# A change to a kernel

A Trainium2 kernel in raw Bass. Each change is traced through the code before it is run; then its result is given, and at the end why.

## The inputs

From the reference program:

~~~python
kernel_name = 'mk_vit_tower_d1_tok_img1024_r4_c116bf'
~~~

The reference program's inputs, by name, type and shape:

~~~text
x: float32 [64, 3, 64, 64]
L0_tok_W: float32 [256, 768]
L0_tok_b: float32 [256]
L0_tok_pos_emb: float32 [16, 256]
L0_attn_W_q: float32 [256, 256]
L0_attn_W_dkv: float32 [256, 64]
L0_attn_W_uk: float32 [64, 256]
L0_attn_W_uv: float32 [64, 256]
L0_attn_W_o: float32 [256, 256]
L0_attn_ln_gamma: float32 [64]
L0_attn_ln_beta: float32 [64]
L0_ffn_gate_w: float32 [8, 256]
L0_ffn_gate_bias: float32 [8]
L0_ffn_w1: float32 [8, 256, 256]
L0_ffn_w3: float32 [8, 256, 256]
L0_ffn_w2: float32 [8, 256, 256]
L0_ffn_sw1: float32 [512, 256]
L0_ffn_sw3: float32 [512, 256]
L0_ffn_sw2: float32 [256, 512]
~~~

## The kernel

This version passes the check below. Parts that the changes do not touch are left out, as marked.

~~~python
from contextlib import ExitStack
import numpy as np
import concourse.bass as bass
from concourse import mybir
F32 = mybir.dt.float32
I32 = mybir.dt.int32
ALU = mybir.AluOpType
ACT = mybir.ActivationFunctionType
AX = mybir.AxisListType
P = 128
IMAGES, CH, IMG, PS = 64, 3, 64, 16
NP = IMG // PS
T = NP * NP
D = 256
KD = D // P
FEAT = CH * PS * PS
KF = FEAT // P
HEADS, HD = 16, 16
HALF = 2
HPH = HEADS // HALF
LAT = 64
TOKENS = IMAGES * T
TILES = TOKENS // P
IPT = P // T
QG = 32
IPG = P // QG
GROUPS = IPT // IPG
E, INTER, TOPK = 8, 256, 2
KI = INTER // P
SINTER = 2 * INTER
KS = SINTER // P
SLOT_TILES = TOKENS * TOPK // P + E
EPS = 1e-5
RING = 4
BLOCKS = SLOT_TILES // RING
C_ID = 0
C_TRI = C_ID + P
C_ONE = C_TRI + P
C_CQ = C_ONE + P
C_SQ = C_CQ + HD
C_CK = C_SQ + HD
C_SK = C_CK + HD
C_CAUSAL = C_SK + HD
C_LT = C_CAUSAL + T
C_THR = C_LT + E * E
C_TILE = C_THR + E
C_MHALF = C_TILE + SLOT_TILES
C_HEAD = C_MHALF + 1
C_END = C_HEAD + HPH
R_POS = 0
R_B = R_POS + D
R_GAM = R_B + D
R_BET = R_GAM + LAT
R_BIAS = R_BET + LAT
R_END = R_BIAS + E
def bc(ap, n, at):
    pairs = [list(x) for x in ap.ap]
    shape = list(ap.shape)
    out = ap.unsqueeze(at)
    shape.insert(at, n)
    return out.broadcast_to(shape)
def tile(i, c):
    return 2 * i + c, c % 2, i + c // 2
def exists(g):
    return not isinstance(g, int) or 0 <= g < TILES
def later(n):
    return not isinstance(n, int) or n > 0
def stages(i, c):
    return {name: tile(i, c + ahead) for name, ahead in (("project", 3), ("spread", 2), ("attend", 1), ("close", 0))
            if exists(tile(i, c + ahead)[0])}
def slots(engine, slot):
    for c in range(-3, 1):
        slot(0, c)
    with engine.Fori(0, TILES // 2 - 2) as i:
        slot(i, 1)
        slot(i, 2)
    for c in range(TILES - 3, TILES):
        slot(0, c)
def build(nc, xp, w_emb, w_qd, w_kv, w_o, w_gs, w_s2, w_e13, w_e2, rows, consts, meta0, table0, out):
    ctx = ExitStack()
    with ctx:
        def sb(name, shape, dt=F32):
            return ctx.enter_context(nc.sbuf_tensor(name, shape, dt))
        def sem(name):
            return ctx.enter_context(nc.semaphore(name))
        bank = [ctx.enter_context(nc.psum_tensor(f"bank{i}", [P, 512], F32)) for i in range(8)]
        pj = [bank[0:2], bank[2:4]]
        at = [bank[4:6], bank[6:8]]
        xn_rows = nc.dram_tensor("xn_rows", (TOKENS, D), F32).ap()
        table = nc.dram_tensor("slot_table", (P * SLOT_TILES, 4), I32).ap()
        y_rows = nc.dram_tensor("y_rows", (TOKENS * TOPK + P * SLOT_TILES, D), F32).ap()
        wemb = sb("wemb", [P, KF, D])
# ... lines 93 to 99 left out
        cst = sb("cst", [P, C_END])
        row = sb("row", [P, R_END])
        ident = cst[:, C_ID:C_ID + P]
        xt = [sb(f"xt{u}", [P, KF, P]) for u in (0, 1)]
# ... lines 104 to 120 left out
        vx = [sb(f"vx{u}", [P, HALF * IPT, P]) for u in (0, 1)]
# ... lines 122 to 133 left out
        G = TILES * E
        rt = sb("rt", [P, 8, G])
        r5 = vx[1][:, 0:4, :].rearrange("p a b -> p (a b)")
        r6 = vx[1][:, 4:8, :].rearrange("p a b -> p (a b)")
        isk = sb("isk", [P, TOPK, G])
        sml = sb("sml", [P, 8, E])
# ... lines 140 to 147 left out
        def part(t, r, n):
            flat = t[:].rearrange("p a b c -> p (a b c)") if len(t.shape) == 4 else t[:].rearrange("p a b -> p (a b)")
            return flat[:, r * n:(r + 1) * n]
        xg = [part(vxT[0], r, D) for r in range(RING)]
        ye = [part(vxT[1], r, D) for r in range(RING)]
        xgT, et, eh, ehT = ([part(vx[0], 2 * n + r, D) for r in (0, 1)] for n in range(4))
        yg = [part(kx[r // 2], r % 2, 2 * TOPK * D).rearrange("p (g k d) -> p g k d", g=2, k=TOPK) for r in range(TILES // 2)]
        names = """ld_const ld_emb ld_qd ld_kv ld_o ld_s ld_e ld_init x_in0 x_in1 padded posb_ok
            emb h_ok h_stat h_aggr h_var h_rstd xn_ok xnT_ps xnT_ok qlat
            qc_ok qs_ok qr_ok l_stat l_aggr l_var l_rstd l_norm l_gam lat_ok latT_ps latT_ok qT_ps qT_ok
            k_ps kc_ok ks_ok kr_ok vT_ps vT_ok kT_ps kx_ok vx_ps vx_ok
            s_ps s_mask s_max s_sub s_exp s_sum s_rec pT_ps pT_ok pv_ps on_ok oT_ps oT_ok o_ps h2_ok
            h2_stat h2_aggr h2_var h2_rstd xn2_ok xn2T_ps xn2T_ok xn2T_kept xn2_free0 xn2_free1 g_ps lg_ok
            sh_ps sh_tanh sh_gate sh_ok hsT_ps hsT_ok z_ps acc_ok
            route d_max d_exp cnt_ps routed scattered tab_in et_ok
            gat0 gat1 gat2 gat3 xgT_ps xgT_ok eh_ps e_tanh e_gate eh_ok ehT_ps ehT_ok y_ps y_ok
            sct0 sct1 sct2 sct3 yg0 yg1 yg2 yg3 f_add f_ok out_a out_b""".split()
        s = {n: sem(n) for n in names}
        x_in = (s["x_in0"], s["x_in1"])
        xn2_free = (s["xn2_free0"], s["xn2_free1"])
        gat = [s[f"gat{r}"] for r in range(RING)]
        sct = [s[f"sct{r}"] for r in range(RING)]
        yg_in = [s[f"yg{r}"] for r in range(4)]
        PAIRS = TILES // 2
        steps_of = {"d": 0}
        block = ctx.enter_context(nc.Block())
        def heads(ap):
            return ap.rearrange("p (h j d) -> p h j d", h=HEADS, j=2)
        def by_head(ap):
            return ap.rearrange("p (h e) -> p h e", e=HD)
        @block.sync
        def _(sp):
            sp.dma_start(xt[0][:], xp[0]).then_inc(x_in[0], 16)
            sp.dma_start(cst[:], consts).then_inc(s["ld_const"], 16)
            sp.dma_start(row[:], rows).then_inc(s["ld_const"], 16)
            sp.dma_start(wqd[:], w_qd).then_inc(s["ld_qd"], 16)
            sp.dma_start(wkv[:], w_kv).then_inc(s["ld_kv"], 16)
            def patches(g):
                sp.wait_ge(s["emb"], g - 1)
                sp.dma_start(xt[g % 2][:], xp[g]).then_inc(x_in[g % 2], 16)
            patches(2)
            patches(3)
            sp.dma_start(wo[:], w_o).then_inc(s["ld_o"], 16)
            sp.dma_start(wgs[:], w_gs).then_inc(s["ld_s"], 16)
            sp.dma_start(ws2[:], w_s2).then_inc(s["ld_s"], 16)
            sp.dma_start(table, table0).then_inc(s["ld_init"], 16)
            sp.dma_start(meta[:], meta0).then_inc(s["ld_init"], 16)
            for g in range(TILES):
                if g + 4 < TILES:
                    patches(g + 4)
                sp.wait_ge(s["xn2_ok"], g + 1)
                sp.dma_start(xn_rows[g * P:(g + 1) * P, :], xn2[g % 2][:]).then_inc(xn2_free[g % 2], 16)
            sp.wait_ge(s["scattered"], 16 * TOPK * TILES)
            sp.dma_start(tb[:], table.rearrange("(p j) c -> p j c", p=P)).then_inc(s["tab_in"], 16)
            for r in range(RING):
                sp.wait_ge(sct[r], 16 * BLOCKS)
            y_tok = y_rows[0:TOKENS * TOPK, :].rearrange("(g p k) d -> p g k d", p=P, k=TOPK)
            for r in range(4):
                sp.dma_start(yg[r], y_tok[:, 2 * r:2 * r + 2]).then_inc(yg_in[r], 16)
            for g in range(0, TILES, 2):
                sp.wait_ge(s["f_ok"], g // 2 + 1)
                sp.dma_start(out[g * P:(g + 1) * P, :], acc[:, g, :]).then_inc(s["out_a"], 16)
            sp.wait_ge(s["out_a"], 16 * PAIRS)
            sp.wait_ge(s["out_b"], 16 * PAIRS)
        @block.gpsimd
        def _(pool):
            for u in (0, 1):
                nc.gpsimd.memset(qT[u][:, HALF * P:], 0.0).then_inc(s["padded"], 1)
                nc.gpsimd.memset(lat[u][:, LAT:], 0.0).then_inc(s["padded"], 1)
            for u in (0, 1):
                nc.gpsimd.memset(xn2[u][:, 0:1], 0.0).then_inc(xn2_free[u], 16)
            def rstd(u, g, src, tag):
                pool.wait_ge(s[tag + "_var"], g + 1)
                nc.gpsimd.tensor_tensor(st[u][:, src + 1:src + 2], st[u][:, src:src + 1], cst[:, C_MHALF:C_MHALF + 1],
                                        ALU.pow).then_inc(s[tag + "_rstd"], 1)
            def slot(i, c):
                now = stages(i, c)
                if "project" in now:
                    a, ua, _ = now["project"]
                    rstd(ua, a, 8, "h")
                if "close" in now:
                    o, uo, _ = now["close"]
                    rstd(uo, o, 32, "h2")
                if "project" in now:
                    rstd(ua, a, 20, "l")
            pool.wait_ge(s["ld_const"], 32)
            slots(pool, slot)
            pool.wait_ge(s["routed"], 1)
            pool.wait_ge(s["ld_init"], 32)
            for c in range(TOPK * TILES):
                nc.gpsimd.indirect_dma_start(
                    out=table, out_offset=bass.IndirectOffsetOnAxis(ap=ki[:, 3, c:c + 1], axis=0),
                    in_=meta[:, c, :], in_offset=None).then_inc(s["scattered"], 16)
            pool.wait_ge(s["tab_in"], 16)
            for u in (0, 1):
                pool.wait_ge(xn2_free[u], 16 * (1 + TILES // 2))
            def gather(j):
                nc.gpsimd.indirect_dma_start(
                    out=xg[j % RING], out_offset=None, in_=xn_rows,
                    in_offset=bass.IndirectOffsetOnAxis(ap=tb[:, j, 0:1], axis=0)).then_inc(gat[j % RING], 16)
            def scatter(j):
                pool.wait_ge(s["y_ok"], j + 1)
                nc.gpsimd.indirect_dma_start(
                    out=y_rows, out_offset=bass.IndirectOffsetOnAxis(ap=tb[:, j, 1:2], axis=0),
                    in_=ye[j % RING], in_offset=None).then_inc(sct[j % RING], 16)
            for j in range(RING):
                gather(j)
            for j in range(SLOT_TILES):
                if j + RING < SLOT_TILES:
                    pool.wait_ge(s["xgT_ps"], j + 1)
                    gather(j + RING)
                if j > 0:
                    scatter(j - 1)
            scatter(SLOT_TILES - 1)
        @block.scalar
        def _(act):
            act.dma_start(wemb[:], w_emb).then_inc(s["ld_emb"], 16)
            act.dma_start(xt[1][:], xp[1]).then_inc(x_in[1], 16)
            def copy(dst, src, ready, at, done):
                act.wait_ge(s[ready], at)
                nc.scalar.copy(dst, src).then_inc(s[done], 1)
            def v_blocks(u, g, hds):
                if hds[0] == 0:
                    act.wait_ge(s["padded"], 4)
                    act.wait_ge(s["vT_ps"], g + 1)
                for hd in hds:
                    m = nc.scalar.activation(vxT[u][:, :, hd, :], pj[u][0][:, 0:D].rearrange("p (a k) -> p a k", k=T),
                                             ACT.Copy, scale=cst[:, C_HEAD + hd:C_HEAD + hd + 1])
                if hds[-1] == HPH - 1:
                    m.then_inc(s["vT_ok"], 1)
            def vx_round(u, g, r):
                copy(vx[u][:, 4 * r:4 * r + 4, :].rearrange("p a b -> p (a b)"), pj[u][r % 2][:],
                     "vx_ps", 4 * g + r + 1, "vx_ok")
            def exp(u, g):
                act.wait_ge(s["s_sub"], g + 1)
                nc.scalar.activation(sc[u][:], sc[u][:], ACT.Exp).then_inc(s["s_exp"], 1)
            def pT_copy(u, g):
                copy(pT[u][:], at[u][1][:], "pT_ps", g + 1, "pT_ok")
            def oT_copy(u, g):
                copy(oT[u][:].rearrange("p (i q) -> p i q", q=T), at[u][1][:].rearrange("p (i q) -> p i q", q=QG)[:, :, 0:T],
                     "oT_ps", g + 1, "oT_ok")
            def slot(i, c):
                now = stages(i, c)
                if "spread" in now:
                    k, uk, _ = now["spread"]
                    copy(latT[uk][:], pj[uk][1][0:LAT, 0:P], "latT_ps", k + 1, "latT_ok")
                if "close" in now:
                    o, uo, _ = now["close"]
                    oT_copy(uo, o)
                if "spread" in now:
                    v_blocks(uk, k, (0, 1))
                if "project" in now:
                    a, ua, _ = now["project"]
                    copy(xnT[ua][:], pj[ua][1][:, 0:D], "xnT_ps", a + 1, "xnT_ok")
                if "spread" in now:
                    v_blocks(uk, k, (2, 3))
                if "attend" in now:
                    q, uq, _ = now["attend"]
                    exp(uq, q)
                if "spread" in now:
                    v_blocks(uk, k, (4, 5, 6, 7))
                if "attend" in now:
                    pT_copy(uq, q)
                if "spread" in now:
                    copy(qT[uk][:, 0:D], pj[uk][0][:, 0:D], "qT_ps", k + 1, "qT_ok")
                    vx_round(uk, k, 0)
                if "close" in now:
                    copy(gxT[uo][:], at[uo][1][:, 0:D], "xn2T_ps", o + 1, "xn2T_ok")
                if "spread" in now:
                    vx_round(uk, k, 1)
                if "close" in now:
                    nc.scalar.copy(xn2T[:, o, :], at[uo][1][:, 0:D]).then_inc(s["xn2T_kept"], 1)
                if "spread" in now:
                    vx_round(uk, k, 2)
                    vx_round(uk, k, 3)
            for e in range(E):
                act.dma_start(we13[:, e, :], w_e13[e]).then_inc(s["ld_e"], 16)
                act.dma_start(we2[:, e, :], w_e2[e]).then_inc(s["ld_e"], 16)
            slots(act, slot)
            def shared(g):
                u = g % 2
                act.wait_ge(s["sh_ps"], g + 1)
                nc.scalar.activation(th[u][:], bank[2 * u][:], ACT.Tanh, scale=0.5).then_inc(s["sh_tanh"], 1)
            def shared_T(g):
                copy(hsT[g % 2][:], bank[4 + g % 2][:], "hsT_ps", g + 1, "hsT_ok")
            act.wait_ge(s["d_max"], 1)
            nc.scalar.activation(rt[:, 0, :], rt[:, 0, :], ACT.Exp).then_inc(s["d_exp"], 1)
            shared(0)
# ... lines 336 to 338 left out
            shared_T(TILES - 1)
            def experts(it, first=False, last=False):
                for u in range(RING):
                    j, b = RING * it + u, u % 2
                    if first and u == 0:
                        copy(xgT[0], bank[0][:, 0:D], "xgT_ps", 1, "xgT_ok")
                        copy(xgT[1], bank[1][:, 0:D], "xgT_ps", 2, "xgT_ok")
                        tanh(0, 0)
                    if not (last and u == RING - 1):
                        tanh(j + 1, 1 - b)
                    if not (last and u >= RING - 2):
                        copy(xgT[b], bank[b][:, 0:D], "xgT_ps", j + 3, "xgT_ok")
                    copy(ehT[b], bank[4 + b][:, 0:INTER], "ehT_ps", j + 1, "ehT_ok")
                    if not (first and u == 0):
                        result(it, u - 1)
                if last:
                    result(it, RING - 1)
            def tanh(j, b):
                act.wait_ge(s["eh_ps"], j + 1)
                nc.scalar.activation(et[b], bank[2 + b][:, 0:INTER], ACT.Tanh, scale=0.5).then_inc(s["e_tanh"], 1)
            def result(it, u):
                j, b = RING * it + u, u % 2
                n = it if u >= 0 else it - 1
                if later(n):
                    act.wait_ge(sct[u % RING], 16 * n)
                copy(ye[u % RING], bank[6 + b][:, 0:D], "y_ps", j + 1, "y_ok")
            experts(0, first=True)
            experts(1)
            with act.Fori(2, BLOCKS - 1) as it:
                experts(it)
            experts(BLOCKS - 1, last=True)
            for g in range(1, TILES, 2):
                act.wait_ge(s["f_ok"], g // 2 + 1)
                act.dma_start(out[g * P:(g + 1) * P, :], acc[:, g, :]).then_inc(s["out_b"], 16)
        @block.vector
        def _(dve):
            dve.wait_ge(s["ld_const"], 32)
            nc.vector.tensor_tensor(posb[:], row[:, R_POS:R_POS + D], row[:, R_B:R_B + D], ALU.add).then_inc(s["posb_ok"], 1)
            def stats(u, g, src, col, ready, tag):
                dve.wait_ge(s["posb_ok"], 1)
                dve.wait_ge(s[ready], g + 1)
                nc.vector.bn_stats(st[u][:, col:col + 6], src).then_inc(s[tag + "_stat"], 1)
                dve.wait_ge(s["posb_ok"], 1)
                dve.wait_ge(s[tag + "_stat"], g + 1)
                nc.vector.bn_aggr(st[u][:, col + 6:col + 8], st[u][:, col:col + 6]).then_inc(s[tag + "_aggr"], 1)
                dve.wait_ge(s[tag + "_aggr"], g + 1)
                nc.vector.tensor_scalar(st[u][:, col + 8:col + 9], st[u][:, col + 7:col + 8], EPS, None,
                                        ALU.add).then_inc(s[tag + "_var"], 1)
            def normed(u, g, dst, src, col, tag, done):
                dve.wait_ge(s[tag + "_rstd"], g + 1)
                nc.vector.tensor_scalar(dst, src, st[u][:, col + 6:col + 7], st[u][:, col + 9:col + 10],
                                        ALU.subtract, ALU.mult).then_inc(s[done], 1)
            def embedded(u, g):
                dve.wait_ge(s["emb"], g + 1)
                nc.vector.tensor_tensor(acc[:, g, :], pj[u][0][:, 0:D], posb[:], ALU.add).then_inc(s["h_ok"], 1)
                stats(u, g, acc[:, g, :], 0, "h_ok", "h")
            def latent(u, g):
                normed(u, g, lat[u][:, 0:LAT], pj[u][0][:, D:D + LAT], 12, "l", "l_norm")
                dve.wait_ge(s["l_norm"], g + 1)
                nc.vector.tensor_tensor(latg[u][:], lat[u][:, 0:LAT], row[:, R_GAM:R_GAM + LAT], ALU.mult).then_inc(s["l_gam"], 1)
                dve.wait_ge(s["l_gam"], g + 1)
                nc.vector.tensor_tensor(lat[u][:, 0:LAT], latg[u][:], row[:, R_BET:R_BET + LAT], ALU.add).then_inc(s["lat_ok"], 1)
            def turn(u, ps, dst, col, ok):
                nc.vector.tensor_tensor(by_head(dst[u][:]), by_head(ps), bc(cst[:, col:col + HD], HEADS, 1),
                                        ALU.mult).then_inc(s[ok], 1)
            def turned(u, g, c, sn, r, tag):
                dve.wait_ge(s[tag + "s_ok"], g + 1)
                for j in (0, 1):
                    nc.vector.tensor_tensor(heads(r[u][:])[:, :, j, :], heads(c[u][:])[:, :, j, :],
                                            heads(sn[u][:])[:, :, 1 - j, :], ALU.add).then_inc(s[tag + "r_ok"], 1)
            def rope_q(u, g):
                turn(u, pj[u][0][:, 0:D], qc, C_CQ, "qc_ok")
                turn(u, pj[u][0][:, 0:D], qs, C_SQ, "qs_ok")
                turned(u, g, qc, qs, qr, "q")
            def k_blocks(u, g, hf):
                dve.wait_ge(s["kT_ps"], g + 1)
                kT = pj[u][1][:, hf * P:(hf + 1) * P].rearrange("p (i k) -> p i k", k=T)
                of = bc(bc(cst[:, C_HEAD:C_HEAD + HPH], T, 2), IPT, 1)
                nc.vector.tensor_tensor(kx[u][:, hf * IPT:(hf + 1) * IPT], bc(kT, HPH, 2), of, ALU.mult).then_inc(s["kx_ok"], 1)
            def masked(u, g):
                dve.wait_ge(s["s_ps"], g + 1)
                nc.vector.tensor_tensor(by_head(sc[u][:]), by_head(at[u][0][:]),
                                        bc(cst[:, C_CAUSAL:C_CAUSAL + T], GROUPS * HEADS, 1), ALU.add).then_inc(s["s_mask"], 1)
            def row_max(u, g):
                dve.wait_ge(s["s_mask"], g + 1)
                nc.vector.tensor_reduce(sx[u][:, 0, :], by_head(sc[u][:]), AX.X, ALU.max).then_inc(s["s_max"], 1)
            def less_max(u, g):
                dve.wait_ge(s["s_max"], g + 1)
                nc.vector.tensor_tensor(by_head(sc[u][:]), by_head(sc[u][:]), bc(sx[u][:, 0, :], T, 2),
                                        ALU.subtract).then_inc(s["s_sub"], 1)
            def row_sum(u, g):
                dve.wait_ge(s["s_exp"], g + 1)
                nc.vector.tensor_reduce(sx[u][:, 1, :], by_head(sc[u][:]), AX.X, ALU.add).then_inc(s["s_sum"], 1)
            def row_factor(u, g):
                dve.wait_ge(s["s_sum"], g + 1)
                nc.vector.reciprocal(sx[u][:, 2, :], sx[u][:, 1, :]).then_inc(s["s_rec"], 1)
            def attended(u, g):
                dve.wait_ge(s["s_rec"], g + 1)
                dve.wait_ge(s["pv_ps"], g + 1)
                nc.vector.tensor_tensor(by_head(on[u][:]), by_head(at[u][0][:]), bc(sx[u][:, 2, :], HD, 2), ALU.mult)\
                    .then_inc(s["on_ok"], 1)
            def residual(u, g):
                dve.wait_ge(s["o_ps"], g + 1)
                nc.vector.tensor_tensor(acc[:, g, :], at[u][0][:, 0:D], acc[:, g, :], ALU.add).then_inc(s["h2_ok"], 1)
            def norm2(u, g, n):
                dve.wait_ge(xn2_free[u], 16 * (n + 1))
                normed(u, g, xn2[u][:], acc[:, g, :], 24, "h2", "xn2_ok")
            def logits(u, g):
                dve.wait_ge(s["g_ps"], g + 1)
                nc.vector.tensor_copy(lg[:, g, :], at[u][0][:, 0:E]).then_inc(s["lg_ok"], 1)
            def slot(i, c):
                now = stages(i, c)
                if "close" in now:
                    o, uo, no = now["close"]
                    attended(uo, o)
                if "project" in now:
                    a, ua, _ = now["project"]
                    embedded(ua, a)
                if "attend" in now:
                    q, uq, _ = now["attend"]
                    masked(uq, q)
                if "project" in now:
                    normed(ua, a, xn[ua][:], acc[:, a, :], 0, "h", "xn_ok")
                if "attend" in now:
                    row_max(uq, q)
                if "spread" in now:
                    k, uk, _ = now["spread"]
                    dve.wait_ge(s["k_ps"], k + 1)
                    turn(uk, pj[uk][1][:, 0:D], kc, C_CK, "kc_ok")
                if "attend" in now:
                    less_max(uq, q)
                if "spread" in now:
                    turn(uk, pj[uk][1][:, 0:D], ks, C_SK, "ks_ok")
                if "close" in now:
                    residual(uo, o)
                if "spread" in now:
                    turned(uk, k, kc, ks, kr, "k")
                if "close" in now:
                    stats(uo, o, acc[:, o, :], 24, "h2_ok", "h2")
                if "project" in now:
                    stats(ua, a, pj[ua][0][:, D:D + LAT], 12, "qlat", "l")
                if "attend" in now:
                    row_sum(uq, q)
                if "spread" in now:
                    k_blocks(uk, k, 0)
                if "attend" in now:
                    row_factor(uq, q)
                if "close" in now:
                    norm2(uo, o, no)
                if "project" in now:
                    latent(ua, a)
                if "spread" in now:
                    k_blocks(uk, k, 1)
                if "project" in now:
                    rope_q(ua, a)
                if "close" in now:
                    logits(uo, o)
            dve.wait_ge(s["posb_ok"], 1)
            slots(dve, slot)
            def shared(g):
                u = g % 2
                dve.wait_ge(s["sh_tanh"], g + 1)
                nc.vector.scalar_tensor_tensor(hs[u][:], th[u][:], 1.0, bank[2 * u][:], ALU.add, ALU.mult).then_inc(s["sh_gate"], 1)
                dve.wait_ge(s["sh_gate"], g + 1)
                nc.vector.scalar_tensor_tensor(hs[u][:], hs[u][:], 0.5, bank[2 * u + 1][:], ALU.mult, ALU.mult).then_inc(s["sh_ok"], 1)
            def shared_add(g):
                dve.wait_ge(s["z_ps"], g + 1)
                nc.vector.tensor_tensor(acc[:, g, :], bank[6 + g % 2][:, 0:D], acc[:, g, :], ALU.add).then_inc(s["acc_ok"], 1)
            steps = [0]
            def step(ins):
                steps[0] += 1
                ins.then_inc(s["route"], 1)
                dve.wait_ge(s["route"], steps[0])
            def e3(ap):
                return ap.rearrange("p (g e) -> p g e", e=E)
            dve.wait_ge(s["lg_ok"], TILES)
            dd, pp, ss, rank, slot = (rt[:, n, :] for n in range(5))
            mx, sm, rs = (sml[:, n, :] for n in range(3))
# ... lines 517 to 560 left out
            for n, of in ((0, slot), (1, pp)):
                step(nc.vector.tensor_tensor(kkv, bc(of, TOPK, 1), isk[:], ALU.mult))
                step(nc.vector.tensor_reduce(kv[:, n, :], kk[:].rearrange("p (a e) -> p a e", e=E), AX.X, ALU.add))
            dve.wait_ge(s["ld_init"], 32)
            step(nc.vector.tensor_copy(meta[:].bitcast(F32)[:, :, 2], kv[:, 1, :]))
            step(nc.vector.tensor_copy(ki[:, 0, :], kv[:, 0, :]))
# ... lines 567 to 583 left out
            def experts(it):
                for u in range(RING):
                    j, b = RING * it + u, u % 2
                    hps = bank[2 + b]
                    dve.wait_ge(s["e_tanh"], j + 1)
                    nc.vector.scalar_tensor_tensor(eh[b], et[b], 1.0, hps[:, 0:INTER], ALU.add, ALU.mult).then_inc(s["e_gate"], 1)
                    dve.wait_ge(s["e_gate"], j + 1)
                    nc.vector.scalar_tensor_tensor(eh[b], eh[b], kk[:, bass.ds(j, 1)], hps[:, INTER:2 * INTER],
                                                   ALU.mult, ALU.mult).then_inc(s["eh_ok"], 1)
            with dve.Fori(0, BLOCKS) as it:
                experts(it)
            for r in range(TILES // 2):
# ... lines 596 to 600 left out
                nc.vector.tensor_tensor(a2, a2, sum2, ALU.add).then_inc(s["f_ok"], 1)
        @block.tensor
        def _(pe):
            def product(dst, pairs):
                for n, (a, b) in enumerate(pairs):
                    m = nc.tensor.matmul(dst, a, b, start=n == 0, stop=n == len(pairs) - 1)
                return m
            def transposed(dst, src, blocks, done):
                for b in range(blocks):
                    m = nc.tensor.transpose(dst[:, b * P:(b + 1) * P], src[:, b * P:(b + 1) * P], ident)
                m.then_inc(s[done], 1)
            def blocks_of(t, n):
                return [t[:, k * P:(k + 1) * P] for k in range(n)]
            def embed(u, g, n):
                pe.wait_ge(x_in[u], 16 * (n + 1))
                if later(n):
                    pe.wait_ge(s["vx_ok"], 4 * (g - 1))
                product(pj[u][0][:, 0:D], [(xt[u][:, k, :], wemb[:, k, :]) for k in range(KF)]).then_inc(s["emb"], 1)
            def xn_t(u, g):
                pe.wait_ge(s["xn_ok"], g + 1)
                transposed(pj[u][1], xn[u], KD, "xnT_ps")
            def q_latent(u, g):
                pe.wait_ge(s["xnT_ok"], g + 1)
                product(pj[u][0][:, 0:D + LAT], list(zip(blocks_of(xnT[u], KD), [wqd[:, k, :] for k in range(KD)])))\
                    .then_inc(s["qlat"], 1)
            def latent_t(u, g):
                pe.wait_ge(s["lat_ok"], g + 1)
                nc.tensor.transpose(pj[u][1][:, 0:P], lat[u][:], ident).then_inc(s["latT_ps"], 1)
            def keys(u, g):
                pe.wait_ge(s["latT_ok"], g + 1)
                product(pj[u][1][:, 0:D], [(latT[u][:], wkv[:, 0:D])]).then_inc(s["k_ps"], 1)
            def values_t(u, g):
                pe.wait_ge(s["qs_ok"], g + 1)
                for hf in range(HALF):
                    m = product(pj[u][0][:, hf * P:(hf + 1) * P], [(wkv[:, D + hf * P:D + (hf + 1) * P], latT[u][:])])
                m.then_inc(s["vT_ps"], 1)
            def k_t(u, g):
                pe.wait_ge(s["kr_ok"], 2 * (g + 1))
                transposed(pj[u][1], kr[u], HALF, "kT_ps")
            def q_t(u, g):
                pe.wait_ge(s["qr_ok"], 2 * (g + 1))
                pe.wait_ge(s["vT_ok"], g + 1)
                transposed(pj[u][0], qr[u], HALF, "qT_ps")
            def values(u, g, rounds):
                for r in rounds:
                    if r == 0:
                        pe.wait_ge(s["qT_ok"], g + 1)
                    elif r == 1:
                        pe.wait_ge(s["kx_ok"], 2 * (g + 1))
                    else:
                        pe.wait_ge(s["vx_ok"], 4 * g + r - 1)
                    for q in range(4):
                        m = nc.tensor.transpose(pj[u][r % 2][:, q * P:(q + 1) * P],
                                                vxT[u][:, 4 * r + q].rearrange("p h k -> p (h k)"), ident)
                    m.then_inc(s["vx_ps"], 1)
            def by_image(b, queries, blocks):
                for hf in range(HALF):
                    for gr in range(GROUPS):
                        c = (hf * GROUPS + gr) * P
                        for n in range(IPG):
                            im = gr * IPG + n
                            m = nc.tensor.matmul(b[n * QG:(n + 1) * QG, c:c + P], queries(hf, im), blocks(hf * IPT + im),
                                                 start=True, stop=True, tile_position=(0, n * QG))
                return m
            def scores(u, g, n):
                pe.wait_ge(s["kx_ok"], 2 * (g + 1))
                pe.wait_ge(s["qT_ok"], g + 1)
                if later(n):
                    pe.wait_ge(s["lg_ok"], g - 1)
                by_image(at[u][0], lambda hf, im: qT[u][:, hf * P + im * T:hf * P + im * T + QG],
                         lambda n: kx[u][:, n].rearrange("p h k -> p (h k)")).then_inc(s["s_ps"], 1)
            def exps_t(u, g):
                pe.wait_ge(s["s_exp"], g + 1)
                transposed(at[u][1], sc[u], GROUPS * HALF, "pT_ps")
            def attend(u, g):
                pe.wait_ge(s["pT_ok"], g + 1)
                pe.wait_ge(s["vx_ok"], 4 * g + 4)
                by_image(at[u][0], lambda hf, im: pT[u][:, hf * GROUPS * P + im * QG:hf * GROUPS * P + (im + 1) * QG],
                         lambda n: vx[u][:, n, :]).then_inc(s["pv_ps"], 1)
            def attended_t(u, g):
                pe.wait_ge(s["on_ok"], g + 1)
                transposed(at[u][1], on[u], GROUPS * HALF, "oT_ps")
            def o_proj(u, g):
                pe.wait_ge(s["oT_ok"], g + 1)
                product(at[u][0][:, 0:D], list(zip(blocks_of(oT[u], KD), [wo[:, k, :] for k in range(KD)]))).then_inc(s["o_ps"], 1)
            def xn2_t(u, g):
                pe.wait_ge(s["xn2_ok"], g + 1)
                transposed(at[u][1], xn2[u], KD, "xn2T_ps")
            def gate(u, g):
                pe.wait_ge(s["xn2T_ok"], g + 1)
                product(at[u][0][:, 0:P], list(zip(blocks_of(gxT[u], KD), [wgs[:, k, 0:P] for k in range(KD)]))).then_inc(s["g_ps"], 1)
            def slot(i, c):
                now = stages(i, c)
                if "project" in now:
                    a, ua, na = now["project"]
                    embed(ua, a, na)
                if "spread" in now:
                    k, uk, _ = now["spread"]
                    latent_t(uk, k)
                if "attend" in now:
                    q, uq, nq = now["attend"]
                    scores(uq, q, nq)
                if "spread" in now:
                    keys(uk, k)
                if "close" in now:
                    o, uo, _ = now["close"]
                    attended_t(uo, o)
                if "spread" in now:
                    values_t(uk, k)
                if "project" in now:
                    xn_t(ua, a)
                if "close" in now:
                    o_proj(uo, o)
                if "project" in now:
                    q_latent(ua, a)
                if "attend" in now:
                    exps_t(uq, q)
                if "spread" in now:
                    k_t(uk, k)
                if "attend" in now:
                    attend(uq, q)
                if "spread" in now:
                    q_t(uk, k)
                if "close" in now:
                    xn2_t(uo, o)
                if "spread" in now:
                    values(uk, k, (0, 1))
                if "close" in now:
                    gate(uo, o)
                if "spread" in now:
                    values(uk, k, (2, 3))
                if c == -2:
                    pe.wait_ge(s["ld_o"], 16)
                    pe.wait_ge(s["ld_s"], 32)
            pe.wait_ge(s["ld_const"], 32)
            pe.wait_ge(s["ld_emb"], 16)
            pe.wait_ge(s["ld_qd"], 16)
            pe.wait_ge(s["ld_kv"], 16)
            pe.wait_ge(s["padded"], 4)
            slots(pe, slot)
            def shared_up(g):
                u = g % 2
                if g >= 2:
                    pe.wait_ge(s["sh_ok"], g - 1)
                for n in (0, 1):
                    m = product(bank[2 * u + n][:], [(xn2T[:, g, k * P:(k + 1) * P], wgs[:, k, E + n * SINTER:E + (n + 1) * SINTER])
                                                     for k in range(KD)])
                m.then_inc(s["sh_ps"], 1)
            def shared_t(g):
                pe.wait_ge(s["sh_ok"], g + 1)
                if g >= 2:
                    pe.wait_ge(s["hsT_ok"], g - 1)
                transposed(bank[4 + g % 2], hs[g % 2], KS, "hsT_ps")
            def shared_down(g):
                pe.wait_ge(s["hsT_ok"], g + 1)
                if g >= 2:
                    pe.wait_ge(s["acc_ok"], g - 1)
                if g == 1:
                    pe.wait_ge(s["routed"], 1)
                product(bank[6 + g % 2][:, 0:D], [(hsT[g % 2][:, k * P:(k + 1) * P], ws2[:, k, :]) for k in range(KS)]).then_inc(s["z_ps"], 1)
            pe.wait_ge(s["lg_ok"], TILES)
            pe.wait_ge(s["xn2T_kept"], TILES)
            shared_up(0)
            shared_up(1)
            pe.wait_ge(s["route"], 13)
            product(bank[7][:, 0:G], [(cst[:, C_TRI:C_TRI + P], rt[:, 5, :])])
            product(bank[7][:, G:2 * G], [(cst[:, C_ONE:C_ONE + P], rt[:, 5, :])]).then_inc(s["cnt_ps"], 1)
            shared_t(0)
            for g in range(2, TILES):
# ... lines 770 to 774 left out
            shared_down(TILES - 1)
            pe.wait_ge(s["ld_e"], 32 * E)
            pe.wait_ge(s["et_ok"], 1)
            pe.wait_ge(s["acc_ok"], TILES)
            def gathered(it, u):
                j = RING * it + u
                pe.wait_ge(gat[u % RING], 16 * (it + 1 + u // RING))
                if u >= 2 or later(it):
                    pe.wait_ge(s["xgT_ok"], j - 1)
                transposed(bank[u % 2], xg[u % RING], KD, "xgT_ps")
            def expert(it, u):
                j = RING * it + u
                col = ti[0:1, j:j + 1] if isinstance(j, int) else ti[0:1, bass.ds(j, 1)]
                return pe.value_load(col, min_val=0, max_val=E - 1)
            def up(it, u):
                j, b = RING * it + u, u % 2
                w = we13[:, expert(it, u), :]
                pe.wait_ge(s["xgT_ok"], j + 1)
                product(bank[2 + b][:], [(xgT[b][:, k * P:(k + 1) * P], w[:, k * 2 * INTER:(k + 1) * 2 * INTER]) for k in range(KD)])\
                    .then_inc(s["eh_ps"], 1)
            def hidden(it, u):
                pe.wait_ge(s["eh_ok"], RING * it + u + 1)
                transposed(bank[4 + u % 2], eh[u % 2], KI, "ehT_ps")
            def down(it, u):
                j, b = RING * it + u, u % 2
                w = we2[:, expert(it, u), :]
                pe.wait_ge(s["ehT_ok"], j + 1)
                product(bank[6 + b][:, 0:D], [(ehT[b][:, k * P:(k + 1) * P], w[:, k * D:(k + 1) * D]) for k in range(KI)])\
                    .then_inc(s["y_ps"], 1)
            def experts(it, first=False, last=False):
                for u in range(RING):
                    if first and u == 0:
# ... lines 807 to 852 left out
def kernel(x, L0_tok_W, L0_tok_b, L0_tok_pos_emb, L0_attn_W_q, L0_attn_W_dkv, L0_attn_W_uk, L0_attn_W_uv, L0_attn_W_o,
# ... lines 854 to 858 left out
    def blocks(w, k):
        w = a(w)
        return np.ascontiguousarray(w.reshape(k, P, -1).transpose(1, 0, 2).reshape(P, -1))
    def spread(v):
        return np.broadcast_to(a(v)[None, :], (P, a(v).shape[0]))
    xs = a(x).reshape(TILES, IPT, CH, NP, PS, NP, PS).transpose(0, 2, 4, 6, 1, 3, 5).reshape(TILES, KF, P, P)
    c, meta, table = constants()
    ins = {
# ... lines 867 to 875 left out
        "rows": np.ascontiguousarray(np.concatenate(
            [np.tile(a(L0_tok_pos_emb), (IPT, 1)), spread(L0_tok_b), spread(L0_attn_ln_gamma), spread(L0_attn_ln_beta),
# ... lines 878 to 881 left out
    args = [nc.dram_tensor(n, v.shape, mybir.dt.from_np(v.dtype), kind="ExternalInput").ap() for n, v in ins.items()]
    args.append(nc.dram_tensor("out", (TOKENS, D), F32, kind="ExternalOutput").ap())
# ... lines 884 to 887 left out
~~~

## The check

Each version is built for the chip and then run in the instruction-level simulator with its race detector on. The run must end, and the outputs must be finite and agree with the reference within bounds. A version can fail by a data race, a semaphore race, a deadlock, NaN or inf, wrong values, a read of memory that it has not written, or a refusal by the build. The simulator fills memory that was never written with NaN and refuses most reads of bytes that still belong to an earlier tile.

## Change 1, to the kernel above

~~~diff
--- before.py
+++ after.py
@@ -152,7 +152,7 @@
         ye = [part(vxT[1], r, D) for r in range(RING)]
         xgT, et, eh, ehT = ([part(vx[0], 2 * n + r, D) for r in (0, 1)] for n in range(4))
         yg = [part(kx[r // 2], r % 2, 2 * TOPK * D).rearrange("p (g k d) -> p g k d", g=2, k=TOPK) for r in range(TILES // 2)]
-        names = """ld_const ld_emb ld_qd ld_kv ld_o ld_s ld_e ld_init x_in0 x_in1 padded posb_ok
+        names = """ld_const ld_row ld_emb0 ld_emb1 ld_qd ld_kv ld_o ld_s ld_e ld_init x_in0 x_in1 padded posb_ok
             emb h_ok h_stat h_aggr h_var h_rstd xn_ok xnT_ps xnT_ok qlat
             qc_ok qs_ok qr_ok l_stat l_aggr l_var l_rstd l_norm l_gam lat_ok latT_ps latT_ok qT_ps qT_ok
             k_ps kc_ok ks_ok kr_ok vT_ps vT_ok kT_ps kx_ok vx_ps vx_ok
@@ -178,8 +178,8 @@
         @block.sync
         def _(sp):
             sp.dma_start(xt[0][:], xp[0]).then_inc(x_in[0], 16)
-            sp.dma_start(cst[:], consts).then_inc(s["ld_const"], 16)
-            sp.dma_start(row[:], rows).then_inc(s["ld_const"], 16)
+            sp.dma_start(wemb[:, KF // 2:], w_emb[:, KF // 2 * D:]).then_inc(s["ld_emb1"], 16)
+            sp.dma_start(row[:], rows).then_inc(s["ld_row"], 16)
             sp.dma_start(wqd[:], w_qd).then_inc(s["ld_qd"], 16)
             sp.dma_start(wkv[:], w_kv).then_inc(s["ld_kv"], 16)
             def patches(g):
@@ -230,7 +230,7 @@
                     rstd(uo, o, 32, "h2")
                 if "project" in now:
                     rstd(ua, a, 20, "l")
-            pool.wait_ge(s["ld_const"], 32)
+            pool.wait_ge(s["ld_const"], 16)
             slots(pool, slot)
             pool.wait_ge(s["routed"], 1)
             pool.wait_ge(s["ld_init"], 32)
@@ -261,7 +261,8 @@
             scatter(SLOT_TILES - 1)
         @block.scalar
         def _(act):
-            act.dma_start(wemb[:], w_emb).then_inc(s["ld_emb"], 16)
+            act.dma_start(wemb[:, 0:KF // 2], w_emb[:, 0:KF // 2 * D]).then_inc(s["ld_emb0"], 16)
+            act.dma_start(cst[:], consts).then_inc(s["ld_const"], 16)
             act.dma_start(xt[1][:], xp[1]).then_inc(x_in[1], 16)
             def copy(dst, src, ready, at, done):
                 act.wait_ge(s[ready], at)
@@ -288,9 +289,15 @@
                      "oT_ps", g + 1, "oT_ok")
             def slot(i, c):
                 now = stages(i, c)
+                if "attend" in now:
+                    q, uq, _ = now["attend"]
+                    vx_round(uq, q, 1)
+                    vx_round(uq, q, 2)
                 if "spread" in now:
                     k, uk, _ = now["spread"]
                     copy(latT[uk][:], pj[uk][1][0:LAT, 0:P], "latT_ps", k + 1, "latT_ok")
+                if "attend" in now:
+                    vx_round(uq, q, 3)
                 if "close" in now:
                     o, uo, _ = now["close"]
                     oT_copy(uo, o)
@@ -302,7 +309,6 @@
                 if "spread" in now:
                     v_blocks(uk, k, (2, 3))
                 if "attend" in now:
-                    q, uq, _ = now["attend"]
                     exp(uq, q)
                 if "spread" in now:
                     v_blocks(uk, k, (4, 5, 6, 7))
@@ -313,13 +319,7 @@
                     vx_round(uk, k, 0)
                 if "close" in now:
                     copy(gxT[uo][:], at[uo][1][:, 0:D], "xn2T_ps", o + 1, "xn2T_ok")
-                if "spread" in now:
-                    vx_round(uk, k, 1)
-                if "close" in now:
                     nc.scalar.copy(xn2T[:, o, :], at[uo][1][:, 0:D]).then_inc(s["xn2T_kept"], 1)
-                if "spread" in now:
-                    vx_round(uk, k, 2)
-                    vx_round(uk, k, 3)
             for e in range(E):
                 act.dma_start(we13[:, e, :], w_e13[e]).then_inc(s["ld_e"], 16)
                 act.dma_start(we2[:, e, :], w_e2[e]).then_inc(s["ld_e"], 16)
@@ -372,7 +372,8 @@
                 act.dma_start(out[g * P:(g + 1) * P, :], acc[:, g, :]).then_inc(s["out_b"], 16)
         @block.vector
         def _(dve):
-            dve.wait_ge(s["ld_const"], 32)
+            dve.wait_ge(s["ld_const"], 16)
+            dve.wait_ge(s["ld_row"], 16)
             nc.vector.tensor_tensor(posb[:], row[:, R_POS:R_POS + D], row[:, R_B:R_B + D], ALU.add).then_inc(s["posb_ok"], 1)
             def stats(u, g, src, col, ready, tag):
                 dve.wait_ge(s["posb_ok"], 1)
@@ -451,6 +452,9 @@
                 if "close" in now:
                     o, uo, no = now["close"]
                     attended(uo, o)
+                if "spread" in now:
+                    k, uk, _ = now["spread"]
+                    rope_q(uk, k)
                 if "project" in now:
                     a, ua, _ = now["project"]
                     embedded(ua, a)
@@ -462,7 +466,6 @@
                 if "attend" in now:
                     row_max(uq, q)
                 if "spread" in now:
-                    k, uk, _ = now["spread"]
                     dve.wait_ge(s["k_ps"], k + 1)
                     turn(uk, pj[uk][1][:, 0:D], kc, C_CK, "kc_ok")
                 if "attend" in now:
@@ -489,8 +492,6 @@
                     latent(ua, a)
                 if "spread" in now:
                     k_blocks(uk, k, 1)
-                if "project" in now:
-                    rope_q(ua, a)
                 if "close" in now:
                     logits(uo, o)
             dve.wait_ge(s["posb_ok"], 1)
@@ -611,11 +612,20 @@
                 m.then_inc(s[done], 1)
             def blocks_of(t, n):
                 return [t[:, k * P:(k + 1) * P] for k in range(n)]
-            def embed(u, g, n):
+            def embed(u, g, n, first):
                 pe.wait_ge(x_in[u], 16 * (n + 1))
                 if later(n):
                     pe.wait_ge(s["vx_ok"], 4 * (g - 1))
-                product(pj[u][0][:, 0:D], [(xt[u][:, k, :], wemb[:, k, :]) for k in range(KF)]).then_inc(s["emb"], 1)
+                for k in range(KF):
+                    if first and k == KF // 2:
+                        pe.wait_ge(s["ld_emb1"], 16)
+                    m = nc.tensor.matmul(pj[u][0][:, 0:D], xt[u][:, k, :], wemb[:, k, :], start=k == 0, stop=k == KF - 1)
+                m.then_inc(s["emb"], 1)
+                if first:
+                    pe.wait_ge(s["ld_const"], 16)
+                    pe.wait_ge(s["ld_qd"], 16)
+                    pe.wait_ge(s["ld_kv"], 16)
+                    pe.wait_ge(s["padded"], 4)
             def xn_t(u, g):
                 pe.wait_ge(s["xn_ok"], g + 1)
                 transposed(pj[u][1], xn[u], KD, "xnT_ps")
@@ -693,13 +703,16 @@
                 now = stages(i, c)
                 if "project" in now:
                     a, ua, na = now["project"]
-                    embed(ua, a, na)
+                    embed(ua, a, na, c == -3)
+                if "attend" in now:
+                    q, uq, nq = now["attend"]
+                    values(uq, q, (1, 2))
                 if "spread" in now:
                     k, uk, _ = now["spread"]
                     latent_t(uk, k)
                 if "attend" in now:
-                    q, uq, nq = now["attend"]
                     scores(uq, q, nq)
+                    values(uq, q, (3,))
                 if "spread" in now:
                     keys(uk, k)
                 if "close" in now:
@@ -724,19 +737,13 @@
                 if "close" in now:
                     xn2_t(uo, o)
                 if "spread" in now:
-                    values(uk, k, (0, 1))
+                    values(uk, k, (0,))
                 if "close" in now:
                     gate(uo, o)
-                if "spread" in now:
-                    values(uk, k, (2, 3))
                 if c == -2:
                     pe.wait_ge(s["ld_o"], 16)
                     pe.wait_ge(s["ld_s"], 32)
-            pe.wait_ge(s["ld_const"], 32)
-            pe.wait_ge(s["ld_emb"], 16)
-            pe.wait_ge(s["ld_qd"], 16)
-            pe.wait_ge(s["ld_kv"], 16)
-            pe.wait_ge(s["padded"], 4)
+            pe.wait_ge(s["ld_emb0"], 16)
             slots(pe, slot)
             def shared_up(g):
                 u = g % 2
~~~

### Trace

1. Hunks in order.
 - Names: `ld_emb` becomes `ld_emb0`/`ld_emb1`; `ld_row` is new.
 - SP: the upper half of `wemb` (KF=6, so k=3..5) replaces the `cst` load; `row` now increments `ld_row`.
 - Pool: `ld_const` wait goes from 32 to 16.
 - ACT queue: lower half of `wemb`, then `cst`, then `xt[1]`.
 - ACT `slot`: `vx_round` 1, 2, 3 move from the "spread" tile to the "attend" tile, at the head of the next slot.
 - DVE: waits `ld_const` 16 and `ld_row` 16; `rope_q` moves from "project" to "spread", one slot later.
 - PE `embed`: gains `first`, the split wait and the four start-up waits.
 - PE `slot`: `values` rounds 1, 2 come after `embed`, round 3 after `scores`, round 0 stays with "spread".
 - PE preamble: only `ld_emb0` remains.

2. Loads and names. `wemb[:, KF // 2:]` is [128, 3, 256] and `w_emb[:, KF // 2 * D:]` starts at column 768 and runs to 1536, 768 elements a row, so the counts agree. The other half is columns 0 to 768. No printed line still names `s["ld_emb"]`. Two semaphores more and one fewer gives a net growth of two in a list of roughly 130 names; the skill states 256 hardware semaphores per NeuronCore, of which some are reserved. Each new load semaphore receives exactly one DMA of 16, so a wait for 16 means that transfer has landed.

3. Does any reader meet `cst`, `row` or `wemb` too early? Pool and DVE each wait `ld_const` 16 themselves; DVE, the only printed reader of `row`, waits `ld_row` 16. PE starts after `ld_emb0`, and `embed` stops at k=3 for `ld_emb1` when `first`, which is c == -3, the first `embed` of all. Before `xn_t` needs `ident`, the `first` branch waits `ld_const`, `ld_qd`, `ld_kv`, `padded`. ACT reads `cst` in `v_blocks`, after `vT_ps`, which PE raises after its own `ld_const` wait. These reads are covered.

4. Slot c=-3: `stages` leaves only project, tile 0 (u=0, n=0). PE: `embed(0)`, `xn_t(0)`, `q_latent(0)`. DVE: `embedded(0)`, `normed`, `stats` with "qlat", `latent(0)`. ACT: `copy(xnT)`. In `embed`, `later(0)` is False, so `vx_ok` is not awaited. The slot finishes.

5. Slot c=-2: project tile 1 (u=1, n = 0 + 1//2 = 0), spread tile 0. PE: `embed(1)` on `pj[1][0]`, no `vx_ok` wait, then `latent_t(0)`, `keys(0)`, `values_t(0)`, and so on.
 Does the later `rope_q(0)` on DVE collide with PE in `pj[0][0]`? DVE has already waited `qlat` for tile 0 in `stats`. PE's next write to `pj[0][0]` is `values_t`, behind `pe.wait_ge(s["qs_ok"], g + 1)`, raised by the second `turn` of that `rope_q`. The first `turn` precedes it in DVE's queue, which the skill describes as strict FIFO, with the next op held until the pipe empties. `latent_t` meanwhile writes `pj[0][1]`, another bank. So no collision there.

6. Still in c=-2: `values(uk, k, (0,))` waits `qT_ok` >= 1, transposes four blocks into `pj[0][0]` and raises `vx_ps` to 1. ACT runs `vx_round(0, 0, 0)`, waiting `vx_ps` >= 1, and raises `vx_ok` to 1. Rounds 1 to 3 of tile 0 no longer appear in this slot on either engine. PE then waits `ld_o` and `ld_s`, which SP issues after `patches(2)` (needs `emb` >= 1) and `patches(3)` (needs `emb` >= 2); both are met by `embed(0)` and `embed(1)`. At the end of the slot: `vx_ps` = 1, `vx_ok` = 1.

7. Slot c=-1: project is `tile(0, 2)` = g 2, u 0, n 1; spread is tile 1; attend is `tile(0, 0)` = tile 0. PE's first call is `embed(ua, a, na, c == -3)`, that is `embed(0, 2, 1, False)`. It waits `x_in[0]` >= 32, which the `xt[0]` load and `patches(2)` supply. Then
 `if later(n): pe.wait_ge(s["vx_ok"], 4 * (g - 1))`
 with n=1 and g=2 asks for `vx_ok` >= 4.

8. Who can bring `vx_ok` from 1 to 4? Only `vx_round` increments it, on ACT. At the head of ACT's slot c=-1 stand `vx_round(uq, q, 1)` and `vx_round(uq, q, 2)` for tile 0, and the first waits `vx_ps` >= 4*0+1+1 = 2. `vx_ps` is incremented only by `values`. The next `values` on PE is `values(uq, q, (1, 2))`, placed after `embed` in the same slot. PE is therefore blocked in front of the instructions that would raise `vx_ps` to 2.

9. Could another engine or an earlier PE instruction break this circle? Round 3 of tile 0 comes later still on PE, after `scores`. Tile 1's round 0 is at the end of slot -1 on PE. The semaphore waits are taken in program order in the PE stream; the skill allows only an LDWEIGHTS to be pulled ahead of in-flight matmuls, and the matmuls stay in order. So PE holds at 1 against 4, ACT at 1 against 2.
 DVE proceeds through `rope_q(1)`, whose `qlat` for tile 1 is already there, then stops in `embedded(2)` on `emb` >= 3. SP goes on to `patches(4)`, which waits `emb` >= 3, and stops. Pool waits for `h_var` of tile 2. Nothing remains runnable.

10. Is the number merely off for this early trip? In the loop, at c=1 with tile a, attend is q = a-2, and `4 * (a - 1)` = 4*(q+1), all four rounds of tile q. The need is a real one, since `embed(a)` overwrites `pj[a % 2][0]`, used by rounds 0 and 2 of tile q. The count was right while all rounds preceded the next slot; moved behind `embed`, three of them lie after the wait on every trip.

11. Remaining places, briefly. `attend` waits `vx_ok` >= 4*g+4 later in the same slot, after round 3, which would be consistent. `vx_round` order against `vx_ps` counts stays 1 to 4 per tile on both engines. `exp` for tile q sits after `vx_round` 3 on ACT, and PE puts round 3 before `exps_t`, so that pair adds no circle. The left-out lines do not touch this wait.

12. Weighing. The loads and the rope move show no fault through slot -2. The circle between `embed(2)` on PE and `vx_round(0, 0, 1)` on ACT holds on every schedule, and it is met in the third slot, before any output. The forecast is a deadlock.

Verdict before the run: it deadlocks (chance of passing: 2 in 100).

### Result

The version deadlocked.

~~~text
DeadlockException: Deadlock detected!
simulate(): machine quiescent with 50 timeline(s) still parked — deadlock:
  core 0 I-128: parked on SemWait { wait: SyncWait { sync_type: semaphore, id: 118, ant_name: Some("h_var"), wait_mode: sem_ge_imm, wait_value: Some(3), wait_reg: None }, receive_overhead_ns: 35 }
  core 0 I-1631: parked on SemWait { wait: SyncWait { sync_type: semaphore, id: 147, ant_name: Some("vx_ok"), wait_mode: sem_ge_imm, wait_value: Some(4), wait_reg: None }, receive_overhead_ns: 29 }
[cut]
~~~

## Trying a fix

Steps 7 to 9 found this. The printed `vx_ok` wait for 4 is `embed` of tile 2, and `h_var` at 3 is Pool behind it; the rest is cut. All four rounds must precede `embed`: its `4 * (g - 1)` also shields `pj[u][1]` from `xn_t`, so a lowered count alone would not serve.

~~~diff
--- before.py
+++ after.py
@@ -702,16 +702,16 @@
             def slot(i, c):
                 now = stages(i, c)
+                if "attend" in now:
+                    q, uq, nq = now["attend"]
+                    values(uq, q, (1, 2))
+                if "spread" in now:
+                    k, uk, _ = now["spread"]
+                    latent_t(uk, k)
+                if "attend" in now:
+                    scores(uq, q, nq)
+                    values(uq, q, (3,))
                 if "project" in now:
                     a, ua, na = now["project"]
                     embed(ua, a, na, c == -3)
-                if "attend" in now:
-                    q, uq, nq = now["attend"]
-                    values(uq, q, (1, 2))
-                if "spread" in now:
-                    k, uk, _ = now["spread"]
-                    latent_t(uk, k)
-                if "attend" in now:
-                    scores(uq, q, nq)
-                    values(uq, q, (3,))
                 if "spread" in now:
                     keys(uk, k)
~~~

PE now issues rounds 1 and 2, `latent_t`, `scores` and round 3 before `embed`, so ACT can finish `vx_round` 1, 2, the `latT` copy and `vx_round` 3, and `vx_ok` reaches `4 * (g - 1)`. DVE reaches `embedded` after `attended` and `rope_q`, neither of which needs this `embed`. Start-up waits still run first, in slot -3. The remaining risk is an ordering fault of the moved `rope_q` or rounds that the deadlock hid; none shows in the printed waits. Chance of passing: 89 in 100.

The patched version passed the check.

The run confirms that the circle is gone and that no race or wrong value hid behind it; it was not run on a chip. The patch cures the fault and gives up the early `embed`, now behind `latent_t`, `scores` and round 3. "All four rounds must precede `embed`" is too strong: round 3 uses `pj[u][1]` and could follow, given a lower count and a `vx_ok` wait in `xn_t`, which is not proven.

## Why change 1 failed

The rule comes from the code: a wait cannot be met by increments that depend on later instructions of the same stream. In the passing kernel `values` issued all four rounds at the end of the tile's "spread" slot, ahead of the next slot's `embed`, so the cumulative count could always be reached.

A chip would hang too (not run): the semaphore circle is in the program, and the Trainium skill page "Debugging Trainium Hangs" names unsatisfiable waits.

The trace in hindsight. The forecast was right. Steps 7 to 9 decided it, and the run of the patched version bears them out: with `embed` behind round 3 the check passes and the count in `embed` stays as it was.

Step 1 is loose in putting `vx_round` 3 at the head of the next slot: only rounds 1 and 2 stand there, and round 3 follows the `latT` copy.

Step 2 is false in "Two semaphores more and one fewer": three names are added and one is removed, net two. "a list of roughly 130 names" is 115 before and 117 after.

Step 5 is too strong in "with the next op held until the pipe empties": the Vector page of the Trainium skill says that a next op that is not held starts earlier.

Step 10 gives a reason for rounds 0 and 2 only. Rounds 1 and 3 use `pj[u][1]`, which `xn_t` overwrites, and `xn_t` has no `vx_ok` wait of its own, so the full count in `embed` guards that bank as well.

The shown part of the message does not list ACT, DVE or SP, so their parks in step 9 rest on the code. Step 11's sentence that the left-out lines do not touch this wait cannot be checked from the print; the circle itself lies in printed lines.

To carry over. When part of a pipelined stage moves behind another instruction of the same engine, recheck every cumulative wait before the new place: if its count includes the moved increments, the engine waits on itself. Lowering the count is sound only if the waiting instruction does not overwrite a buffer that the moved work still uses, and if every later write that relied on the old count is behind another wait that covers it. Otherwise the moved work has to come before the waiting instruction or use another buffer, or the missing wait has to be added.
